# A change to a kernel

A Trainium2 kernel in raw Bass. Each change is traced through the code before it is run; then its result is given, and at the end why.

## The inputs

From the reference program:

~~~python
kernel_name = 'mk_adaln_d2_jaxref_r8_18d290'
~~~

The reference program's inputs, by name, type and shape:

~~~text
L0_attn_x: float32 [8, 512, 128]
L0_attn_Wq: float32 [128, 128]
L0_attn_Wk: float32 [128, 128]
L0_attn_Wv: float32 [128, 128]
L0_attn_Wo: float32 [128, 128]
L0_attn_Wg1: float32 [128, 8]
L0_attn_Wg2: float32 [8, 128]
L0_attn_ln_w: float32 [128]
L0_attn_ln_b: float32 [128]
L0_ffn_gate_w: float32 [9, 128]
L0_ffn_dyn_gate_w: float32 [8, 64, 128]
L0_ffn_dyn_up_w: float32 [8, 64, 128]
L0_ffn_dyn_down_w: float32 [8, 128, 64]
L0_ffn_sh_gate_w: float32 [1, 256, 128]
L0_ffn_sh_up_w: float32 [1, 256, 128]
L0_ffn_sh_down_w: float32 [1, 128, 256]
L0_c: float32 [8, 128]
L0_wmod: float32 [128, 768]
L1_attn_W_DQ: float32 [128, 32]
L1_attn_b_DQ: float32 [32]
L1_attn_W_UQ: float32 [32, 1024]
L1_attn_b_UQ: float32 [1024]
L1_attn_W_DKV: float32 [128, 32]
L1_attn_b_DKV: float32 [32]
L1_attn_W_UK: float32 [32, 1024]
L1_attn_b_UK: float32 [1024]
L1_attn_W_UV: float32 [32, 1024]
L1_attn_b_UV: float32 [1024]
L1_attn_W_QR: float32 [32, 256]
L1_attn_b_QR: float32 [256]
L1_attn_W_KR: float32 [128, 32]
L1_attn_b_KR: float32 [32]
L1_attn_W_O: float32 [1024, 128]
L1_attn_b_O: float32 [128]
L1_ffn_w1: float32 [512, 128]
L1_ffn_b1: float32 [512]
L1_ffn_w2: float32 [128, 512]
L1_ffn_b2: float32 [128]
L1_c: float32 [8, 128]
L1_wmod: float32 [128, 768]
~~~

## The kernel

This version passes the check below. Parts that the changes do not touch are left out, as marked.

~~~python
from contextlib import ExitStack
import numpy as np
import concourse.bass as bass
from concourse import mybir
F32 = mybir.dt.float32
F32R = mybir.dt.float32r
ALU = mybir.AluOpType
ACT = mybir.ActivationFunctionType
AX = mybir.AxisListType
P = 128
B, N, D = 8, 512, 128
T = N // P
HEADS0, HD0 = 16, 8
G0, J0 = 4, 4
EPS = 1e-5
SA, CA, SB, CB = range(4)
def steps(eng, step, late):
    step(0, 1, None, 0)
    with eng.Fori(0, (B - 2) // 2) as i:
        step(2 * i + 1, 2 * i + 2, 2 * i, 1)
        step(2 * i + 2, 2 * i + 3, 2 * i + 1, 0)
    step(B - 1, None, B - 2, 1)
    late(B - 1)
def apart(eng, passed):
    eng.sem_inc(passed, 1)
# ... lines 26 to 39 left out
class Linear:
    def __init__(self, m):
# ... lines 42 to 48 left out
        self.minus_half = m.sb("minus_half", [P, T])
# ... lines 50 to 61 left out
def prepare(nc, a, k, w):
    with ExitStack() as stack:
# ... lines 64 to 79 left out
        step, rows_ready = m.sem("gate_step"), m.sem("rows_ready")
        rows_stored = m.sem("rows_stored")
        with nc.Block() as block:
# ... lines 83 to 98 left out
            def _(eng):
                eng.memset(w.minus_half[:, :], -0.5)
# ... lines 101 to 127 left out
            def _(eng):
                cols = ps_col[:, 0:8 * B].rearrange("p (l c b) -> p l c b", l=2, c=4)
                eng.wait_ge(cols_done, 1)
                for n, plus in ((SA, 0.0), (CA, 1.0), (SB, 0.0), (CB, 1.0)):
                    eng.tensor_scalar(k.mods[:, :, n, :], cols[:, :, n, :], plus, None, ALU.add)
# ... lines 133 to 135 left out
                eng.tensor_scalar(gate_neg[:, :, :], rows, -1.0, None, ALU.mult).then_inc(step, 1)
                eng.wait_ge(step, 1)
                eng.scalar_tensor_tensor(gate_abs[:, :, :], rows, 0.25, gate_neg[:, :, :], ALU.max, ALU.max).then_inc(step, 1)
                eng.wait_ge(step, 2)
                eng.scalar_tensor_tensor(gate_rows[:, :, :], gate_sign[:, :, :], -1.0, gate_abs[:, :, :],
                                         ALU.add, ALU.mult).then_inc(rows_ready, 1)
                eng.wait_ge(spread_in, 16)
                eng.tensor_copy(w.spread[:, :, :, :], spread_raw[:, :, :, :])
def layer_norm_stats(eng, rows, stats, moments, stats_done, moments_done, passed, s):
    for t in range(T):
        last = eng.bn_stats(stats[:, t, :], rows(t))
    last.then_inc(stats_done, 1)
    eng.wait_ge(stats_done, s + 1)
    apart(eng, passed)
    for t in range(T):
        last = eng.bn_aggr(moments[:, t, :], stats[:, t, :])
    last.then_inc(moments_done, 1)
def linear_attention(nc, a, k, w):
    with ExitStack() as stack:
# ... lines 155 to 157 left out
        minus_half, v_heads, w_in, x_in, W_IN = w.minus_half, w.v_heads, w.w_in, w.x_in, w.W_IN
# ... lines 159 to 169 left out
        q_heads = m.sb("q_heads", [P, 2, G0, J0, N // 1], F32R)
        k_stack = m.sb("k_stack", [P, 2, G0, N], F32R)
        k_tok, v_tok = m.sb("k_tok", [P, 2, T, D]), m.sb("v_tok", [P, 2, T, D])
        gate = m.sb("gate", [P, 2, N])
        masked = m.sb("masked", [P, 4, 4 * P])
        state = m.sb("state", [P, D])
        gated = m.sb("gated", [P, N])
        stats2, moments2 = m.sb("stats2", [P, T, 6]), m.sb("moments2", [P, T, 2])
        var_eps2, rstd2, shift2 = m.sb("var_eps2", [P, T]), m.sb("rstd2", [P, T]), m.sb("shift2", [P, T])
        on, oT, wo_g = m.sb("on", [P, T, D]), m.sb("oT", [P, N]), m.sb("wo_g", [P, D])
        ps_t, ps_e, ps_o, ps_s, ps_y = m.ps("ps_t"), [m.ps("ps_e0"), m.ps("ps_e1")], m.ps("ps_o"), m.ps("ps_s"), m.ps("ps_y")
        ps_p = [m.ps("ps_p0"), m.ps("ps_p1")]
        S = m.sem
        wg_t, wg_c, wg_m, w_ready = S("wg_t"), S("wg_c"), S("wg_m"), S("w_ready")
        stats_done, moments_done, ve_done, rstd_done = S("stats_done"), S("moments_done"), S("ve_done"), S("rstd_done")
        xn_done, turned, hT_done, kT_turned, k_tok_done = S("xn_done"), S("turned"), S("hT_done"), S("kT_turned"), S("k_tok_done")
        filled, emptied = [S("filled0"), S("filled1")], [S("emptied0"), S("emptied1")]
        cos_done, sin_done, rot_done, hi_done, lo_done = S("cos_done"), S("sin_done"), S("rot_done"), S("hi_done"), S("lo_done")
        q_heads_v, q_heads_a, v_heads_done = S("q_heads_v"), S("q_heads_a"), S("v_heads_done")
        energy_done, masked_done, av_done = S("energy_done"), S("masked_done"), S("av_done")
        state_sum, state_done, o_done, gated_done = S("state_sum"), S("state_done"), S("o_done"), S("gated_done")
        o_turned, stats2_done, moments2_done, ve2_done, rstd2_done, shift2_done = (
            S("o_turned"), S("stats2_done"), S("moments2_done"), S("ve2_done"), S("rstd2_done"), S("shift2_done"))
        on_done, on_turned, oT_done, wo_g_done, y_done, x_done = (
            S("on_done"), S("on_turned"), S("oT_done"), S("wo_g_done"), S("y_done"), S("x_done"))
        USES = (6 + 2 * G0) // 2
        Q, Q_ROT, K, K_ROT, V, GATE, QS, KS = 0, 1, 2, 3, 4, 5, 6, 6 + G0
        def nth(n, s):
            return s * USES + n // 2 + 1
        with nc.Block() as block:
            @block.sync
            def _(eng):
                with eng.Fori(1, B) as s:
                    eng.wait_ge(x_in, s * 16)
                    w.load_x(eng, a, k, s)
            @block.gpsimd
            def _(eng):
                eng.wait_ge(w_in, W_IN)
                def norm_rstd(s):
                    eng.wait_ge(moments_done, s + 1)
                    apart(eng, k.passed)
# ... lines 211 to 218 stand in the diff
                        eng.tensor_tensor(act[n][:, :], act[n][:, :], cos[:, :], ALU.mult).then_inc(cos_done, 1)
                    for i, n in enumerate("qk"):
                        eng.wait_ge(hi_done, 2 * s + i + 1)
                        rot = qr[p] if n == "q" else kr
                        eng.tensor_tensor(lo[n][:, :], rot[:, :], hi[n][:, :].bitcast(F32), ALU.subtract).then_inc(lo_done, 1)
                    eng.wait_ge(emptied[0], nth(V, s))
                    apart(eng, k.passed)
                    for j in range(J0):
                        cols = lambda t: t.rearrange("p t (g j c) -> p t g j c", g=G0, j=J0)[:, :, :, j, :]
                        last = eng.tensor_copy(cols(v_heads[:, p, :, j, :]), cols(v_tok[:, p, :, :]))
# ... lines 229 to 245 stand in the diff
                eng.transpose(ps_t[0:8, 0:P], wg1[:, :], k.ident[:, :]).then_inc(wg_t, 1)
                eng.wait_ge(wg_c, 1)
                eng.matmul(ps_t[:, 0:D], wg1T[:, :], wg2[:, :], start=True, stop=True).then_inc(wg_m, 1)
                eng.wait_ge(w_ready, 2)
                def turn(s):
                    eng.wait_ge(xn_done, s + 1)
                    eng.wait_ge(k_tok_done, s)
                    for t in range(T):
                        last = eng.transpose(ps_t[:, t * P:(t + 1) * P], xn[:, t, :], k.ident[:, :])
                    last.then_inc(turned, 1)
                def project(s, n):
                    eng.wait_ge(hT_done, s + 1)
                    eng.wait_ge(emptied[n % 2], s * USES + n // 2)
                    if n == V:
                        for t in range(T):
                            last = eng.matmul(ps_p[0][:, t * P:(t + 1) * P], hT[:, t * P:(t + 1) * P], wv[:, :], start=True, stop=True)
                    else:
                        last = eng.matmul(ps_p[n % 2][:, :], {Q: wq, Q_ROT: wq_rot, K: wk, K_ROT: wk_rot, GATE: wg}[n][:, :], hT[:, :],
                                          start=True, stop=True)
                    last.then_inc(filled[n % 2], 1)
                def spread_parts(s, i):
                    name, first = (("q", QS), ("k", KS))[i]
                    eng.wait_ge(lo_done, 2 * s + i + 1)
                    for g in range(G0):
                        n = first + g
                        eng.wait_ge(emptied[n % 2], s * USES + n // 2)
                        eng.matmul(ps_p[n % 2][:, :], spread[:, 2 * i, g, :], hi[name][:, :], start=True, stop=False)
                        eng.matmul(ps_p[n % 2][:, :], spread[:, 2 * i + 1, g, :], lo[name][:, :],
                                   start=False, stop=True).then_inc(filled[n % 2], 1)
                def turn_k(s):
                    for t in range(T):
                        last = eng.transpose(ps_t[:, t * P:(t + 1) * P], kr[:, t * P:(t + 1) * P], k.ident[:, :])
                    last.then_inc(kT_turned, 1)
                def energy(s, p, n):
                    c, g = divmod(n, G0)
                    if c == 0:
                        if g < 3:
                            eng.wait_ge(q_heads_v, 3 * s + g + 1)
                        else:
                            eng.wait_ge(q_heads_a, s + 1)
                        eng.wait_ge(emptied[(KS + g) % 2], nth(KS + g, s))
# ... lines 287 to 294 left out
                        eng.wait_ge(gated_done, s)
                        eng.wait_ge(v_heads_done, s + 1)
                        eng.wait_ge(k_tok_done, s + 1)
                    if g == 0 and c > 0:
                        eng.wait_ge(state_done, s * 3 + c)
                        eng.matmul(ps_o[:, out], state[:, :], qr[p][:, out], start=True, stop=False,
                                   skip_group_check=True)
                    if g == 0 and c < T - 1:
                        eng.wait_ge(state_done, s * 3 + c)
                        eng.matmul(ps_s[:, 0:D], k_tok[:, p, c, :], v_tok[:, p, c, :], start=(c == 0),
                                   stop=(c == T - 2), skip_group_check=True).then_inc(state_sum, 1)
                    eng.wait_ge(masked_done, s * 16 + n + 1)
                    for j in range(J0):
                        last = eng.matmul(ps_o[32 * g:32 * g + 32, out], v_heads[:, p, c, j, 32 * g:32 * g + 32],
                                          masked[:, n % 4, j * P:(j + 1) * P], start=(c == 0 and j == 0),
                                          stop=(j == J0 - 1), skip_group_check=True)
                    last.then_inc(av_done, 1)
                def turn_gated(s):
                    eng.wait_ge(gated_done, s + 1)
                    eng.wait_ge(x_done, s)
                    for t in range(T):
                        last = eng.transpose(ps_y[:, t * P:(t + 1) * P], gated[:, t * P:(t + 1) * P], k.ident[:, :])
                    last.then_inc(o_turned, 1)
                def turn_normed(s):
                    eng.wait_ge(on_done, s + 1)
                    for t in range(T):
                        last = eng.transpose(ps_y[:, t * P:(t + 1) * P], on[:, t, :], k.ident[:, :])
                    last.then_inc(on_turned, 1)
                def product_out(s):
                    eng.wait_ge(oT_done, s + 1)
                    eng.wait_ge(wo_g_done, s + 1)
                    for t in range(T):
                        last = eng.matmul(ps_y[:, t * P:(t + 1) * P], oT[:, t * P:(t + 1) * P], wo_g[:, :],
                                          start=True, stop=True)
                    last.then_inc(y_done, 1)
                def step(s, front, late, p):
                    energy(s, p, 0)
                    energy(s, p, 1)
                    for n in range(16):
                        if n < 2:
                            values(s, p, n)
                        if n + 2 < 16:
# ... lines 337 to 352 stand in the diff
                        turn_k(front)
                def late(s):
                    turn_normed(s)
                    product_out(s)
                turn(0)
                for n in range(6):
                    project(0, n)
                spread_parts(0, 0)
                spread_parts(0, 1)
                turn_k(0)
                steps(eng, step, late)
            @block.scalar
            def _(eng):
                eng.wait_ge(wg_t, 1)
# ... lines 367 to 373 stand in the diff
                                   scale=k.mods[:, 0, CA, bass.ds(s, 1)], bias=k.mods[:, 0, SA, bass.ds(s, 1)]).then_inc(hT_done, 1)
                    def split(i):
                        eng.wait_ge(rot_done, 2 * s + i + 1)
                        rot = (qr[p], kr)[i]
                        eng.activation(hi["qk"[i]][:, :], rot[:, :], ACT.Copy).then_inc(hi_done, 1)
                    for n, name in enumerate(("q", "q_rot", "k", "k_rot")):
# ... lines 380 to 385 stand in the diff
                    eng.wait_ge(filled[1], nth(GATE, s))
                    eng.activation(gate[:, p, :], ps_p[1][:, :], ACT.Tanh, scale=0.5).then_inc(emptied[1], 1)
                    split(1)
                    eng.wait_ge(q_heads_v, 3 * s)
                    for g in range(G0):
                        n = QS + g
                        eng.wait_ge(filled[n % 2], nth(n, s))
                        if g == 3:
                            eng.wait_ge(q_heads_a, s)
                        eng.activation(q_stack[:, g, :], ps_p[n % 2][:, :], ACT.Copy).then_inc(emptied[n % 2], 1)
                    for g in range(G0):
                        n = KS + g
                        eng.wait_ge(filled[n % 2], nth(n, s))
                        eng.activation(k_stack[:, p, g, :], ps_p[n % 2][:, :], ACT.Copy).then_inc(emptied[n % 2], 1)
                    eng.wait_ge(kT_turned, s + 1)
                    eng.activation(k_tok[:, p, :, :].rearrange("p t d -> p (t d)"), ps_t[:, :], ACT.Copy).then_inc(k_tok_done, 1)
                    eng.wait_ge(emptied[1], nth(QS + 3, s))
                    eng.wait_ge(emptied[1], nth(QS + 3, s))
                    for j in range(J0):
                        last = eng.activation(q_heads[:, p, 3, j, :], q_stack[:, 3, :], ACT.Copy, scale=head_rows[:, j:j + 1])
                    last.then_inc(q_heads_a, 1)
                def late(s):
                    eng.wait_ge(shift2_done, s + 1)
                    eng.wait_ge(rstd2_done, s + 1)
                    for t in range(T):
                        last = eng.activation(on[:, t, :], ps_y[:, t * P:(t + 1) * P], ACT.Identity,
                                              scale=rstd2[:, t:t + 1], bias=shift2[:, t:t + 1])
                    last.then_inc(on_done, 1)
# ... lines 414 to 423 stand in the diff
            def _(eng):
                eng.wait_ge(w_in, W_IN)
                for src, rot in ((wq, wq_rot), (wk, wk_rot)):
                    for half in (0, 1):
                        of = lambda t, h: t[:, :].rearrange("p (n h r) -> p n h r", h=2, r=4)[:, :, h, :]
                        last = eng.tensor_copy(of(rot, half), of(src, 1 - half))
                last.then_inc(w_ready, 1)
                def norm_stats(s):
                    eng.wait_ge(x_in, s * 16 + 16)
                    layer_norm_stats(eng, lambda t: k.x[:, s, t, :], stats, moments, stats_done, moments_done, k.passed, s)
                def normalise(s):
                    eng.wait_ge(rstd_done, s + 1)
                    eng.wait_ge(turned, s)
                    for t in range(T):
                        last = eng.tensor_scalar(xn[:, t, :], k.x[:, s, t, :], moments[:, t, 0:1], rstd[:, t:t + 1],
                                                 ALU.subtract, ALU.mult)
                    last.then_inc(xn_done, 1)
                def times_sine(s, i):
                    name = "qk"[i]
                    eng.wait_ge(emptied[1], nth(2 * i + 1, s))
                    eng.tensor_tensor(act[name + "_rot"][:, :], act[name + "_rot"][:, :], sin[:, :], ALU.mult).then_inc(sin_done, 1)
                def rotate(s, p, i):
                    name = "qk"[i]
                    eng.wait_ge(sin_done, 2 * s + i + 1)
                    eng.wait_ge(cos_done, 2 * s + i + 1)
                    if name == "k":
                        eng.wait_ge(kT_turned, s)
                        eng.wait_ge(lo_done, 2 * s)
                    rot = qr[p] if name == "q" else kr
                    eng.tensor_tensor(rot[:, :], act[name][:, :], act[name + "_rot"][:, :], ALU.add).then_inc(rot_done, 1)
                def split_heads(s, p):
                    for g in range(3):
                        eng.wait_ge(emptied[g % 2], nth(QS + g, s))
                        for j in range(J0):
                            last = eng.tensor_scalar(q_heads[:, p, g, j, :], q_stack[:, g, :], head_rows[:, j:j + 1],
                                                     None, ALU.mult)
                        last.then_inc(q_heads_v, 1)
                def mask(s, n):
                    c, g = divmod(n, G0)
                    eng.wait_ge(energy_done, s * 16 + n + 1)
                    if n >= 4:
                        eng.wait_ge(av_done, s * 16 + n - 3)
                    eng.tensor_tensor(masked[:, n % 4, :].rearrange("p (j n) -> p j n", j=J0),
                                      ps_e[n % 2][:, :].rearrange("p (j n) -> p j n", j=J0),
                                      causal[:, :].unsqueeze(1).to_broadcast([P, J0, P]), ALU.mult).then_inc(masked_done, 1)
                    if g == 1 and c < T - 1:
                        eng.wait_ge(state_sum, s * 3 + c + 1)
                        eng.tensor_tensor(state[:, :], ps_s[:, 0:D], own_head[:, :], ALU.mult).then_inc(state_done, 1)
                def gate_out(s, p):
# ... lines 473 to 478 stand in the diff
                def add_out(s):
                    eng.wait_ge(y_done, s + 1)
                    xs = k.x[:, s, :, :].rearrange("p t d -> p (t d)")
                    eng.tensor_tensor(xs, ps_y[:, :], xs, ALU.add).then_inc(x_done, 1)
# ... lines 483 to 506 stand in the diff
                normalise(0)
                for i in range(2):
                    times_sine(0, i)
                    rotate(0, 0, i)
                split_heads(0, 0)
                steps(eng, step, late)
def pairs_of(eng, body):
    body(0, 0)
    with eng.Fori(0, (B - 2) // 2) as i:
        body(2 * i + 1, 1)
        body(2 * i + 2, 0)
    body(B - 1, 1)
def one_ahead(eng, body):
    body(0, 1, 0)
    with eng.Fori(0, (B - 2) // 2) as i:
        body(2 * i + 1, 2 * i + 2, 1)
        body(2 * i + 2, 2 * i + 3, 0)
    body(B - 1, None, 1)
def neighbours(eng, body):
    body(0, 1, 0, None)
    with eng.Fori(0, (B - 2) // 2) as i:
        body(2 * i + 1, 2 * i + 2, 1, 2 * i)
        body(2 * i + 2, 2 * i + 3, 0, 2 * i + 1)
    body(B - 1, None, 1, B - 2)
class Norm:
    def __init__(self, m, k, layer, shift, scale):
        tag = f"n{layer}{shift}_"
        self.k, self.layer, self.shift, self.scale = k, layer, shift, scale
        self.stats, self.moments = m.sb(tag + "stats", [P, 2, T, 6]), m.sb(tag + "moments", [P, 2, T, 2])
        self.var_eps, self.rstd = m.sb(tag + "var_eps", [P, 2, T]), m.sb(tag + "rstd", [P, 2, T])
        self.minus_half = m.sb(tag + "minus_half", [P, T])
        self.xn = m.sb(tag + "xn", [P, 2, T, D])
        self.power_ready = m.sem(tag + "power_ready")
        self.stats_done, self.moments_done = m.sem(tag + "stats_done"), m.sem(tag + "moments_done")
        self.ve_done, self.rstd_done = m.sem(tag + "ve_done"), m.sem(tag + "rstd_done")
        self.xn_done, self.turned, self.h_done = m.sem(tag + "xn_done"), m.sem(tag + "turned"), m.sem(tag + "h_done")
    def pool_setup(self, eng):
        eng.memset(self.minus_half[:, :], -0.5).then_inc(self.power_ready, 1)
        eng.wait_ge(self.power_ready, 1)
    def pool_rstd(self, eng, s, p):
        eng.wait_ge(self.moments_done, s + 1)
        apart(eng, self.k.passed)
        eng.tensor_scalar(self.var_eps[:, p, :], self.moments[:, p, :, 1], EPS, None, ALU.add).then_inc(self.ve_done, 1)
        eng.wait_ge(self.ve_done, s + 1)
        eng.tensor_tensor(self.rstd[:, p, :], self.var_eps[:, p, :], self.minus_half[:, :], ALU.pow).then_inc(self.rstd_done, 1)
    def vector_stats(self, eng, s, p):
# ... lines 553 to 556 left out
        apart(eng, self.k.passed)
# ... lines 558 to 657 left out
def route(nc, a, k, r, m, logits, weights):
    batches, ps_w, w_in, w_turned, w_done, w_low = weights
    S8 = [P, TILES, E_DYN]
    SKJ = [P, TILES, TOP_K, E_DYN]
    best, index, index_f = m.sb("r_best", S8), m.sb("r_index", S8, mybir.dt.uint32), m.sb("r_index_f", S8)
    negated, size = m.sb("r_negated", S8), m.sb("r_size", S8)
    apart, larger, close, expo = (m.sb(n, SKJ) for n in ("r_apart", "r_larger", "r_close", "r_expo"))
# ... lines 665 to 670 left out
    before = [m.sb("r_before0", [P, TILES + 1, E_DYN]), m.sb("r_before1", [P, TILES + 1, E_DYN])]
# ... lines 672 to 676 left out
    step = m.sem("r_step")
# ... lines 678 to 685 left out
    with nc.Block() as block:
# ... lines 687 to 713 left out
        def _(eng):
            eng.wait_ge(apart_done, 1)
            eng.activation(expo[:, :, :, :].rearrange("p t k j -> p (t k j)"),
                           apart[:, :, :, :].rearrange("p t k j -> p (t k j)"), ACT.Exp).then_inc(expo_done, 1)
# ... lines 718 to 725 left out
        def _(eng):
            steps = [0]
            def then(ins):
                steps[0] += 1
                ins.then_inc(step, 1)
                eng.wait_ge(step, steps[0])
# ... lines 732 to 734 left out
            eng.tensor_tensor(apart[:, :, :, :], over_k(best[:, :, :]), over_j(best[:, :, 0:TOP_K]), ALU.subtract).then_inc(apart_done, 1)
# ... lines 736 to 749 left out
            then(eng.scalar_tensor_tensor(flat4(close), flat4(larger), 2.0 * JITTER, flat4(apart), ALU.mult, ALU.add))
            eng.wait_ge(expo_done, 1)
            then(eng.scalar_tensor_tensor(flat4(larger), flat4(close), 0.0, flat4(expo), ALU.is_ge, ALU.mult))
            for j in range(TOP_K):
                last = eng.tensor_reduce(kept_sum[:, :, j], larger[:, :, j, j:E_DYN], AX.X, ALU.add)
            eng.tensor_reduce(whole[:, :], expo[:, :, 0, :], AX.X, ALU.add)
            for j in range(3):
                last = eng.tensor_reduce(head_sum[:, :, j], expo[:, :, 0, 0:j + 1], AX.X, ALU.add)
# ... lines 758 to 761 left out
            then(eng.tensor_reduce(total[:, :], slot_w[:, :, :], AX.X, ALU.add))
# ... lines 763 to 768 left out
            then(eng.tensor_reduce(rw[:, :, :], weighed[:, :, :, :].rearrange("p t k e -> p t e k"), AX.X, ALU.add))
# ... lines 770 to 774 left out
            while reach < TILES:
                src, dst = before[cur], before[1 - cur]
                eng.tensor_copy(dst[:, 1:reach + 1, :], src[:, 1:reach + 1, :])
                then(eng.tensor_tensor(dst[:, reach + 1:TILES + 1, :], src[:, reach + 1:TILES + 1, :],
                                       src[:, 1:TILES + 1 - reach, :], ALU.add))
                reach, cur = 2 * reach, 1 - cur
            then(eng.tensor_tensor(count[:, :, :], ps_in[:, 0:TILES * E_DYN].rearrange("p (t e) -> p t e", e=E_DYN),
                                   before[cur][:, 0:TILES, :], ALU.add))
            then(eng.scalar_tensor_tensor(fits[:, :, :], count[:, :, :], float(CAPACITY), mask[:, :, :], ALU.is_le, ALU.mult))
            eng.tensor_tensor(masked_l[:, :, :], logits[:, :, 0:E_DYN], fits[:, :, :], ALU.mult)
            then(eng.tensor_scalar(penalty[:, :, :], fits[:, :, :], -1.0, 1e30, ALU.add, ALU.mult))
            then(eng.tensor_tensor(masked_l[:, :, :], masked_l[:, :, :], penalty[:, :, :], ALU.add))
# ... lines 787 to 791 left out
            eng.tensor_reduce(dyn_sum[:, :], expo9[:, :, 0:E_DYN], AX.X, ALU.add)
            then(eng.tensor_reduce(all_sum[:, :], expo9[:, :, :], AX.X, ALU.add))
# ... lines 794 to 805 left out
def expert_layers(nc, a, k, r, raw):
    with ExitStack() as stack:
# ... lines 808 to 816 left out
        ps_y, ps_t = m.ps("e_ps_y"), m.ps("e_ps_t")
# ... lines 818 to 823 left out
        with nc.Block() as block:
# ... lines 825 to 830 left out
            def _(eng):
# ... lines 832 to 838 left out
                def body(s, nxt, p):
# ... lines 840 to 844 left out
                    eng.tensor_tensor(xs, scaled[:, p, :], xs, ALU.add).then_inc(x_done, 1)
# ... lines 846 to 848 left out
            def _(eng):
# ... lines 850 to 861 left out
                def turn_weights(s, p):
                    eng.wait_ge(pair_done, s + 1)
                    eng.wait_ge(stacked_done, s)
                    apart(eng, k.passed)
# ... lines 866 to 873 left out
                def down(s, u):
# ... lines 875 to 877 left out
                    for t in range(T):
                        last = eng.matmul(ps_y[:, t * P:(t + 1) * P], hidden[:, u % 2, t * P:(t + 1) * P], r.down[:, u, :],
# ... lines 880 to 914 left out
            def _(eng):
                eng.wait_ge(consts_in, 32)
                eng.tensor_copy(pick[:, :, :], pick_raw[:, :, :]).then_inc(ready, 1)
                def stack_parts(s, p):
                    eng.wait_ge(rounded_done, s + 1)
                    eng.scalar_tensor_tensor(stacked[:, p, :], rounded[:, p, :].bitcast(F32), low_rows[:, :], ps_t[0:64, :],
                                             ALU.mult, ALU.add).then_inc(stacked_done, 1)
# ... lines 922 to 932 left out
                def scale(s, p):
                    eng.wait_ge(down_done, s * UNITS + UNITS)
                    eng.tensor_tensor(scaled[:, p, :].rearrange("p (t d) -> p t d", t=T), ps_y[:, :].rearrange("p (t d) -> p t d", t=T),
# ... lines 936 to 1014 left out
def fold_latent(nc, a, k, w, raw):
    with ExitStack() as stack:
# ... lines 1017 to 1025 left out
        turned, copied, products, met_done, placed, step = (m.sem("f_" + n) for n in
                                                            ("turned", "copied", "products", "met_done", "placed", "step"))
        with nc.Block() as block:
# ... lines 1029 to 1057 left out
            def _(eng):
# ... lines 1059 to 1061 left out
                eng.tensor_copy(bias2_hi[:, :, :], bias2[:, :, :]).then_inc(step, 1)
# ... lines 1063 to 1066 left out
                eng.wait_ge(step, 1)
                eng.scalar_tensor_tensor(w.bias[:, :, :], bias2_hi[:, :, :].bitcast(F32), low2[:, :], bias2[:, :, :], ALU.mult, ALU.add)
# ... lines 1069 to 1071 left out
                eng.tensor_copy(rounded[:, :], ps["query"][:, :]).then_inc(step, 1)
                eng.wait_ge(step, 2)
                for copy in range(2):
                    eng.scalar_tensor_tensor(w.query[:, :, copy, :], rounded[:, :].bitcast(F32).rearrange("p (h c) -> p h c", h=H1), low_w[:, :],
                                             ps["query"][:, :].rearrange("p (h c) -> p h c", h=H1), ALU.mult, ALU.add)
                eng.wait_ge(placed, 2)
                eng.tensor_tensor(w.const[:, :], ps["const"][:, 0:D], b_o[:, :], ALU.add)
def latent_attention(nc, a, k, w):
    with ExitStack() as stack:
# ... lines 1081 to 1093 left out
        ps_v, ps_y = m.ps("a_ps_v"), m.ps("a_ps_y")
# ... lines 1095 to 1112 left out
        with nc.Block() as block:
            @block.gpsimd
            def _(eng):
# ... lines 1116 to 1122 left out
                def body(front, back, late, nxt, p):
                    if late is not None:
# ... lines 1125 to 1129 left out
                        eng.tensor_tensor(k.x[:, late, :, :], k.x[:, late, :, :],
                                          const_g[:, :].unsqueeze(1).to_broadcast([P, T, D]), ALU.add).then_inc(pre_done, 1)
                    for h in range(H1):
                        if h == 4 and nxt is not None:
                            norm.pool_rstd(eng, nxt, 1 - p)
                        if h == 7 and front is not None:
                            eng.wait_ge(emptied[TOP % 2], nth(TOP, front))
                            apart(eng, k.passed)
                            eng.dma_start(q_hi[DKV:DKV + 1, p, :, :].rearrange("o h (t n) -> o (h t) n", t=T),
                                          shift[:, :]).then_inc(shift_in, 16)
                        if back is not None and h < H1 - 1:
                            if h == RING:
                                eng.wait_ge(totals_done, back * 2 + 1)
                            for t in range(1, T):
# ... lines 1144 to 1146 left out
                                eng.tensor_tensor(expo_sum[:, h % RING, :], expo[:, h % RING, 0, :] if t == 1 else expo_sum[:, h % RING, :], expo[:, h % RING, t, :],
                                                  ALU.add).then_inc(added if t < T - 1 else summed, 1)
# ... lines 1149 to 1153 left out
            def _(eng):
                eng.wait_ge(pool_ready, 3)
                norm.tensor_turn(eng, ps_y, 0, 0)
# ... lines 1157 to 1207 left out
                def totals(s, quad):
# ... lines 1209 to 1211 left out
                    for j in range(4):
                        last = eng.matmul(ps_y[DC * j:DC * (j + 1), :], ones[:, :], expo_sum[:, (4 * quad + j) % RING, :],
                                          start=True, stop=True, skip_group_check=True)
                    last.then_inc(totals_done, 1)
                def output(s):
                    eng.wait_ge(mixed_done, s * 2 + 2)
                    eng.wait_ge(out_w_done, s + 1)
                    for t in range(T):
                        for g in range(2):
                            last = eng.matmul(ps_y[:, t * P:(t + 1) * P], mixedT[:, g, t * P:(t + 1) * P], out_w[:, g, :],
                                              start=(g == 0), stop=(g == 1))
                    last.then_inc(y_done, 1)
                def body(front, back, late, nxt, p):
                    if front is not None:
                        queries(front, p, 0)
                    for h in range(H1):
                        for t in range(T):
# ... lines 1229 to 1238 left out
                            if nxt is not None and (h, t) == (6, 2):
# ... lines 1240 to 1243 left out
                                norm.tensor_turn(eng, ps_y, nxt, 1 - p)
# ... lines 1245 to 1275 left out
            def _(eng):
                norm.scalar_modulate(eng, ps_y, hT[:, :], 0).then_inc(h_done, 1)
# ... lines 1278 to 1294 left out
                def keep_total(s, quad):
                    eng.wait_ge(totals_done, s * 2 + quad + 1)
                    eng.activation(total[:, quad, :], ps_y[:, :], ACT.Copy).then_inc(total_kept, 1)
                def body(front, back, late, nxt, p):
                    if front is not None:
                        query_hi(front, p, 0)
                    for h in range(H1):
                        for t in range(T):
# ... lines 1303 to 1314 left out
                            if nxt is not None and h == 7 and t == 1:
                                norm.scalar_modulate(eng, ps_y, hT[:, :], nxt).then_inc(h_done, 1)
# ... lines 1317 to 1328 left out
            def _(eng):
# ... lines 1330 to 1332 left out
                def latent_low(s, p):
                    eng.wait_ge(lat_hi_done, s + 1)
                    eng.scalar_tensor_tensor(q_lat[:, :], q_lat_hi[:, :].bitcast(F32), w.q_low[:, :], ps_f[LAT % 2][:, :],
                                             ALU.mult, ALU.add).then_inc(emptied[LAT % 2], 1)
# ... lines 1337 to 1340 left out
                def add_value_bias(s, p):
                    eng.wait_ge(filled[VALUE % 2], nth(VALUE, s))
                    eng.tensor_tensor(value[:, p, :, :], ps_f[VALUE % 2][:, 0:T * DC].rearrange("p (t c) -> p t c", t=T),
                                      w.kv_bias[:, :].unsqueeze(1).to_broadcast([P, T, DC]), ALU.add).then_inc(emptied[VALUE % 2], 1)
# ... lines 1345 to 1354 left out
                def add_output(s):
# ... lines 1356 to 1358 left out
                    eng.tensor_tensor(xs, ps_y[:, :], xs, ALU.add).then_inc(x_done, 1)
                def add_last(s):
                    h = H1 - 1
                    for t in range(1, T):
# ... lines 1363 to 1366 left out
                        eng.tensor_tensor(expo_sum[:, h % RING, :], expo[:, h % RING, 0, :] if t == 1 else expo_sum[:, h % RING, :],
                                          expo[:, h % RING, t, :], ALU.add).then_inc(last_added if t < T - 1 else last_summed, 1)
# ... lines 1369 to 1412 left out
def binarise(nc, a, k, w):
    with ExitStack() as stack:
# ... lines 1415 to 1423 left out
        with nc.Block() as block:
# ... lines 1425 to 1462 left out
            def _(eng):
                eng.wait_ge(sizes_done, 1)
                eng.tensor_reduce(sum1[:, :], size1[:, :, :], AX.X, ALU.add).then_inc(sums_done, 1)
                eng.wait_ge(sizes_done, 2)
                eng.tensor_reduce(sum2[:, :], size2[:, :], AX.X, ALU.add).then_inc(sums_done, 1)
# ... lines 1468 to 1472 left out
def feed_forward(nc, a, k, w, out):
    with ExitStack() as stack:
# ... lines 1475 to 1480 left out
        ps_up, ps_y, ps_h = [m.ps(f"d_ps_up{q}") for q in range(Q1)], [m.ps(f"d_ps_y{p}") for p in (0, 1)], m.ps("d_ps_h")
# ... lines 1482 to 1485 left out
        with nc.Block() as block:
# ... lines 1487 to 1493 left out
            def _(eng):
                norm.pool_setup(eng)
                norm.pool_rstd(eng, 0, 0)
                def body(s, nxt, p):
# ... lines 1498 to 1504 left out
                    eng.tensor_tensor(k.x[:, s, :, :], k.x[:, s, :, :],
                                      gate_b2[:, p, :].unsqueeze(1).to_broadcast([P, T, D]), ALU.add).then_inc(pre_done, 1)
                one_ahead(eng, body)
            @block.tensor
            def _(eng):
                norm.tensor_turn(eng, ps_h, 0, 0)
                def body(s, nxt, p):
# ... lines 1512 to 1516 left out
                    for q in range(Q1):
                        eng.wait_ge(gelu_done, s * Q1 + q + 1)
                        for t in range(T):
                            last = eng.matmul(ps_y[p][:, t * P:(t + 1) * P], hidden[:, p, q, t * P:(t + 1) * P], w.sign2T[:, q, :],
# ... lines 1521 to 1541 left out
            def _(eng):
# ... lines 1543 to 1548 left out
                def finish(s, p):
                    eng.wait_ge(y_done, s + 1)
                    eng.wait_ge(gates_done, s + 1)
                    eng.tensor_tensor(scaled[:, p, :].rearrange("p (t d) -> p t d", t=T), ps_y[p][:, :].rearrange("p (t d) -> p t d", t=T),
# ... lines 1553 to 1556 left out
                    eng.tensor_tensor(xs, scaled[:, p, :], xs, ALU.add).then_inc(x_done, 1)
# ... lines 1558 to 1567 left out
class Kept:
    def __init__(self, nc, m):
# ... lines 1570 to 1573 left out
        self.passed, self.gates_in = m.sem("passed"), m.sem("gates_in")
# ... lines 1575 to 1650 left out
~~~

## The check

Each version is built for the chip and then run in the instruction-level simulator with its race detector on. The run must end, and the outputs must be finite and agree with the reference within bounds. A version can fail by a data race, a semaphore race, a deadlock, NaN or inf, wrong values, a read of memory that it has not written, or a refusal by the build. The simulator fills memory that was never written with NaN and refuses most reads of bytes that still belong to an earlier tile. The race detector takes semaphore waits and drains, with what follows from them, as order. Queue order serves between TensorE's matmuls and transposes, except in the row-tile case below; on another engine it does not order a compute instruction's write after an earlier compute instruction's read, whatever the distance. It also counts as data races, when nothing orders them, two engines on one PSUM bank and 32-partition quadrant, reads included; two matmuls from different row tiles of one tiling mode into one bank and quadrant; and two Pool instructions in which different Q7 cores both read or both write the same 16 partitions, the cores being counted from each operand's start partition. A wait on an engine's compute instruction covers its earlier compute instructions. Most reads of SBUF or PSUM bytes last written under another tensor's name are refused, padding included.

## Change 1, to the kernel above

~~~diff
--- before.py
+++ after.py
@@ -211,8 +211,16 @@
                     eng.tensor_scalar(var_eps[:, :], moments[:, :, 1], EPS, None, ALU.add).then_inc(ve_done, 1)
                     eng.wait_ge(ve_done, s + 1)
                     eng.tensor_tensor(rstd[:, :], var_eps[:, :], minus_half[:, :], ALU.pow).then_inc(rstd_done, 1)
-                def front(s, p):
+                def late_rstd(s):
+                    eng.wait_ge(moments2_done, s + 1)
+                    apart(eng, k.passed)
+                    eng.tensor_scalar(var_eps2[:, :], moments2[:, :, 1], 4 * EPS, None, ALU.add).then_inc(ve2_done, 1)
+                    eng.wait_ge(ve2_done, s + 1)
+                    eng.tensor_tensor(rstd2[:, :], var_eps2[:, :], minus_half[:, :], ALU.pow).then_inc(rstd2_done, 1)
+                def front(s, p, late_of=None):
                     norm_rstd(s)
+                    if late_of is not None:
+                        late_rstd(late_of)
                     for i, n in enumerate("qk"):
                         bank = 2 * i
                         eng.wait_ge(emptied[0], nth(bank, s))
@@ -229,17 +237,14 @@
                     last.then_inc(v_heads_done, 1)
                 def step(s, front_of, late_of, p):
                     if front_of is not None:
-                        front(front_of, 1 - p)
+                        front(front_of, 1 - p, late_of)
+                    else:
+                        late_rstd(late_of)
                     eng.wait_ge(y_done, s)
                     eng.tensor_tensor(wo_g[:, :], wo[:, :], k.gates[:, s, 0, :], ALU.mult).then_inc(wo_g_done, 1)
-                    eng.wait_ge(moments2_done, s + 1)
-                    apart(eng, k.passed)
-                    eng.tensor_scalar(var_eps2[:, :], moments2[:, :, 1], 4 * EPS, None, ALU.add).then_inc(ve2_done, 1)
-                    eng.wait_ge(ve2_done, s + 1)
-                    eng.tensor_tensor(rstd2[:, :], var_eps2[:, :], minus_half[:, :], ALU.pow).then_inc(rstd2_done, 1)
                 front(0, 0)
                 eng.wait_ge(k.gates_in, 16)
-                steps(eng, step, lambda s: None)
+                steps(eng, step, late_rstd)
             @block.tensor
             def _(eng):
                 eng.wait_ge(w_in, W_IN)
@@ -337,16 +342,16 @@
                             energy(s, p, n + 2)
                         if n >= 2:
                             values(s, p, n)
-                        if late is not None and n == 4:
+                        if front is not None and n == 4:
+                            turn(front)
+                        if front is not None and 5 <= n < 11:
+                            project(front, n - 5)
+                        if late is not None and n == 10:
                             turn_normed(late)
-                        if late is not None and n == 6:
+                        if late is not None and n == 12:
                             product_out(late)
-                        if front is not None and n == 5:
-                            turn(front)
-                        if front is not None and 7 <= n < 13:
-                            project(front, n - 7)
-                    if front is not None:
-                        spread_parts(front, 0)
+                        if front is not None and n == 14:
+                            spread_parts(front, 0)
                     turn_gated(s)
                     if front is not None:
                         spread_parts(front, 1)
@@ -367,7 +372,7 @@
                 eng.activation(wg1T[:, :], ps_t[0:8, 0:P], ACT.Copy).then_inc(wg_c, 1)
                 eng.wait_ge(wg_m, 1)
                 eng.activation(wg[:, :], ps_t[:, 0:D], ACT.Copy).then_inc(w_ready, 1)
-                def front(s, p):
+                def front(s, p, late_of=None):
                     eng.wait_ge(turned, s + 1)
                     eng.wait_ge(filled[1], s * USES)
                     eng.activation(hT[:, :], ps_t[:, :], ACT.Identity,
@@ -380,6 +385,8 @@
                         eng.wait_ge(filled[n % 2], nth(n, s))
                         eng.wait_ge(rot_done, 2 * s)
                         eng.activation(act[name][:, :], ps_p[n % 2][:, :], ACT.Silu).then_inc(emptied[n % 2], 1)
+                    if late_of is not None:
+                        late(late_of)
                     eng.wait_ge(filled[0], nth(V, s))
                     eng.activation(v_tok[:, p, :, :].rearrange("p t d -> p (t d)"), ps_p[0][:, :], ACT.Copy).then_inc(emptied[0], 1)
                     split(0)
@@ -414,10 +421,10 @@
                     eng.wait_ge(on_turned, s + 1)
                     eng.activation(oT[:, :], ps_y[:, :], ACT.Identity, scale=lnw[:, :], bias=lnb[:, :]).then_inc(oT_done, 1)
                 def step(s, front_of, late_of, p):
-                    if late_of is not None:
+                    if front_of is not None:
+                        front(front_of, 1 - p, late_of)
+                    else:
                         late(late_of)
-                    if front_of is not None:
-                        front(front_of, 1 - p)
                 front(0, 0)
                 steps(eng, step, late)
             @block.vector
@@ -473,6 +480,9 @@
                     eng.wait_ge(av_done, s * 16 + 16)
                     eng.wait_ge(o_turned, s)
                     eng.scalar_tensor_tensor(gated[:, :], gate[:, p, :], 1.0, ps_o[:, :], ALU.add, ALU.mult).then_inc(gated_done, 1)
+                def late_stats(s):
+                    eng.wait_ge(o_turned, s + 1)
+                    layer_norm_stats(eng, lambda t: ps_y[:, t * P:(t + 1) * P], stats2, moments2, stats2_done, moments2_done, k.passed, s)
                 def late_shift(s):
                     eng.wait_ge(rstd2_done, s + 1)
                     eng.scalar_tensor_tensor(shift2[:, :], moments2[:, :, 0], -1.0, rstd2[:, :], ALU.mult, ALU.mult).then_inc(shift2_done, 1)
@@ -483,24 +493,25 @@
                 def step(s, front, late, p):
                     for n in range(16):
                         mask(s, n)
-                        if late is not None and n == 0:
-                            late_shift(late)
                         if front is not None and n == 1:
                             norm_stats(front)
-                        if front is not None and n == 4:
+                        if late is not None and n == 4:
+                            late_stats(late)
+                        if late is not None and n == 6:
+                            late_shift(late)
+                        if front is not None and n == 3:
                             normalise(front)
-                        if late is not None and n == 8:
+                        if late is not None and n == 14:
                             add_out(late)
-                        if front is not None and n in (10, 13):
-                            times_sine(front, n // 13)
-                        if front is not None and n in (12, 15):
-                            rotate(front, 1 - p, n // 15)
+                        if front is not None and n in (8, 11):
+                            times_sine(front, n // 11)
+                        if front is not None and n in (9, 12):
+                            rotate(front, 1 - p, n // 12)
                     gate_out(s, p)
                     if front is not None:
                         split_heads(front, 1 - p)
-                    eng.wait_ge(o_turned, s + 1)
-                    layer_norm_stats(eng, lambda t: ps_y[:, t * P:(t + 1) * P], stats2, moments2, stats2_done, moments2_done, k.passed, s)
                 def late(s):
+                    late_stats(s)
                     late_shift(s)
                     add_out(s)
                 norm_stats(0)
~~~

### Trace

1. Hunks, in order.
 - Pool: the `var_eps2`/`rstd2` block becomes `late_rstd(s)`. It is called inside `front` after `norm_rstd`, or alone at the last step, or as the final `late`. Touches `moments2_done`, `ve2_done`, `rstd2_done`.
 - Tensor: `turn` to n=4, `project` to n=5..10, `turn_normed` to n=10, `product_out` to n=12, `spread_parts(front, 0)` to n=14. Banks ps_t, ps_p, ps_y.
 - Scalar: `late(late_of)` moves inside `front`, between the four Silus and the V copy.
 - Vector: `late_stats(s)` leaves the end of step s for n=4 of step s+1. `late_shift` goes to 6, `normalise` to 3, `add_out` to 14, sines to 8 and 11, rotates to 9 and 12. `late` starts with `late_stats`.

2. Pool counts. `steps` calls step(0,1,None), then (1,2,0), (2,3,1) … (6,7,5), then (7,None,6), then late(7). `late_rstd` runs for none, 0, 1 … 5, 6 and 7: eight increments in order, so `wait_ge(ve2_done, s + 1)` matches. `else: late_rstd(late_of)` is reached only with late_of=6, never None. Vector calls `late_stats` for 0..6 in steps 1..7 and for 7 in `late`, also eight. Counts agree.

3. Names. Scalar `front` calls `late`, defined below it; the first call, `front(0, 0)`, comes after both definitions and has late_of None. In Vector the step parameter `late` is only a number there. Indices: 8//11=0, 11//11=1, 9//12=0, 12//12=1. The build sees no new operand.

4. Does a middle step (s=3, front 4, late 2) lock? Tensor n=4: `turn(4)` waits `xn_done` 5, given by `normalise` at Vector n=3. That needs `rstd_done` 5 from Pool, whose `norm_rstd(4)` needs `moments_done` 5 from Vector n=1. Pool reaches it after wo_g of step 2, which waits `y_done` 2, and product_out(1) in Tensor step 2 gives that. `turn` also waits `k_tok_done` 4, from the end of step 2. It clears.

5. Vector n=4: `late_stats(2)` waits `o_turned` 3, from turn_gated(2) at the end of Tensor step 2. Pool's `late_rstd(2)` then has `moments2_done` 3, and Vector n=6 `late_shift(2)` gets `rstd2_done` 3. Pool has no other wait on another engine between. Masks 5 and 6 need energies issued at Tensor n=3 and 4; n=4 issues energy 6 before `turn`. This link closes.

6. Scalar against Tensor. Scalar waits for the four Silus, filled at Tensor n=5..8, then `late(2)`: shift2 and rstd2 are there, `on` is written, then it waits `on_turned` 3. Tensor gets to `turn_normed(2)` at n=10 after V (n=9) and GATE (n=10). V waits `emptied[0]` = 4*7+2 = 30, which the K Silu meets; GATE waits `emptied[1]` = 30, which the K_ROT Silu meets. Both precede `late` on Scalar, so no V drain is needed to reach `turn_normed`. Had project 4 or 5 needed V drained there would be a cycle; `emptied[n % 2], s * USES + n // 2` shows not.

7. Tensor n=12: `product_out(2)` waits `oT_done` 3, given by Scalar after `on_turned`, and `wo_g_done` 3, from Pool's step 2. Pool now has wo_g(3) last, waiting `y_done` 3, which this very product gives; product_out(3) is a step later. No cycle.

8. Tensor n=14: `spread_parts(4, 0)` waits `lo_done` 9. Pool needs `hi_done` 9; Scalar's `split(0)` needs `rot_done` 9 from Vector n=9. For parts 8 and 9, `emptied` must reach 4*7+4 = 32, so Scalar must drain QS and QS+1, after `split(1)`, which waits `rot_done` 10 from Vector n=12. Vector n=12 needs mask 12, with energy 12 issued at Tensor n=10 and, for n>=4, `av_done` 3*16+9 from earlier values. The rotate needs `cos_done` 10 and `lo_done` 8, both available. Scalar's `q_heads_v` 12 was made by split_heads(3) in step 2. So Tensor does not wait for its own later values(15).

9. Vector n=14: `add_out(2)` waits `y_done` 3, given at Tensor n=12, which needs mask 12 only. Then `turn_gated(3)` waits `x_done` 3 and `gated_done` 4; mask 15 and values(15) precede. The unprinted part of `energy` is unchanged; if it waits on the mask two tiles back, that mask is already issued in each case above.

10. Step 7: no front; Scalar `late(6)`, Tensor n=10 and 12 serve it, Pool does late_rstd(6), wo_g(7) after `y_done` 7, late_rstd(7). Tensor `late(7)` needs `wo_g_done` 8 and `on_done` 8. Vector `late(7)` runs stats, shift, add. It ends. Step 0 has `x_done` 0 and no late part.

11. Is ps_y shared by two accesses at once? Sequence for late 2: turn_gated(2), o_turned, bn_stats; moments2_done, rstd2_done, shift2_done; Scalar `on` reads; on_done; turn_normed; oT read; oT_done; product_out; y_done; add_out; x_done; turn_gated(3). Each arrow is a semaphore and each engine's earlier reads are covered by its later increment. One chain throughout, so the PSUM skill's bank-by-quadrant collision does not arise.

12. Write after read on one engine. `stats2` rewritten by bn_stats(2): its last reader bn_aggr(1) incremented `moments2_done`, Pool waited for it, and Vector then waited `rstd2_done` in late_shift(1). `moments2`: late_shift(1) read it; Vector later waited `y_done` 2, which follows shift2_done through Scalar and Tensor. `rstd2` and `shift2`: Scalar's `on` read precedes `y_done` 2, before late_stats(2). Pool's `var_eps2`: the old pow is covered because Vector waited `rstd2_done` before the new `moments2_done`. All ordered.

13. Earlier writes. `xn` at n=3: `wait_ge(turned, s)`. `qr[1 - p]` at n=9: readers are Tensor values of step s-1, covered by `energy_done` of step s, and the older hi and lo, covered through `lo_done` into Tensor. `kr` at n=12: `kT_turned` and `lo_done` waits stay. `act`: Silus wait `rot_done` 2*s.

14. `hT` for 4 is written after `turned` 5, past all project(3) reads. `v_tok` and `gate` of the same parity: Scalar waits `filled` of Tensor step 3, and Tensor has by then waited `v_heads_done` and `gated_done` of step 2. `hi`, and `lo` through `emptied`, follow the same Tensor order. ps_t: turn after `k_tok_done`, turn_k after Scalar read it for `hT`, which `hT_done` gave to project.

15. `spread_parts` between values(14) and values(15) uses ps_p, while values accumulate in ps_o. The PSUM skill confines a start's bit clearing to its own bank, so the ps_o sums survive.

16. Semaphores: each reordered wait counts increments of a single engine in program order; `passed` has no wait in the printed lines. late_rstd opens with a wait and `apart`, as the moved block did.

17. Weighing: no cycle, unordered pair or miscount is found. The riskiest access is Vector's bn_stats of ps_y within the next step, closed by `wait_ge(x_done, s)` before turn_gated and `wait_ge(on_done, s + 1)` before turn_normed. The forecast is that the version passes; the residual risk is in the omitted energy lines.

Verdict before the run: it passes the check (chance of passing: 87 in 100).

### Result

The version passed the check.

## Why change 1 passed

A near version deadlocked:

~~~text
DeadlockException: Deadlock detected!
simulate(): machine quiescent with 31 timeline(s) still parked — deadlock:
  Core 0: PL waits for DVE, DVE waits for PL.
  The program has branches, so an instruction said to be still to come may never run.
  Core 0: PL is stuck at I-217 (EventSemaphore, just before kernel.py:237): moments2_done (Sem150) is 0 and must be >= 1. DVE I-1893 (BNStatsAggregate, kernel.py:151) would add 1, but comes 16 instructions after I-1873, where DVE is stuck; 3 more instructions would add to it.
  Core 0: DVE is stuck at I-1873 (EventSemaphore, just before kernel.py:437): rstd_done (Sem123) is 2 and must be >= 3. PL I-234 (TensorTensor, kernel.py:2
~~~

From that version to this one (the hunks that bear on the fault; 4 others are left out):

~~~diff
--- before.py
+++ after.py
@@ -212,6 +212,14 @@
                     eng.wait_ge(ve_done, s + 1)
                     eng.tensor_tensor(rstd[:, :], var_eps[:, :], minus_half[:, :], ALU.pow).then_inc(rstd_done, 1)
-                def front(s, p):
+                def late_rstd(s):
+                    eng.wait_ge(moments2_done, s + 1)
+                    apart(eng, k.passed)
+                    eng.tensor_scalar(var_eps2[:, :], moments2[:, :, 1], 4 * EPS, None, ALU.add).then_inc(ve2_done, 1)
+                    eng.wait_ge(ve2_done, s + 1)
+                    eng.tensor_tensor(rstd2[:, :], var_eps2[:, :], minus_half[:, :], ALU.pow).then_inc(rstd2_done, 1)
+                def front(s, p, late_of=None):
                     norm_rstd(s)
+                    if late_of is not None:
+                        late_rstd(late_of)
                     for i, n in enumerate("qk"):
                         bank = 2 * i
@@ -230,15 +238,12 @@
                 def step(s, front_of, late_of, p):
                     if front_of is not None:
-                        front(front_of, 1 - p)
+                        front(front_of, 1 - p, late_of)
+                    else:
+                        late_rstd(late_of)
                     eng.wait_ge(y_done, s)
                     eng.tensor_tensor(wo_g[:, :], wo[:, :], k.gates[:, s, 0, :], ALU.mult).then_inc(wo_g_done, 1)
-                    eng.wait_ge(moments2_done, s + 1)
-                    apart(eng, k.passed)
-                    eng.tensor_scalar(var_eps2[:, :], moments2[:, :, 1], 4 * EPS, None, ALU.add).then_inc(ve2_done, 1)
-                    eng.wait_ge(ve2_done, s + 1)
-                    eng.tensor_tensor(rstd2[:, :], var_eps2[:, :], minus_half[:, :], ALU.pow).then_inc(rstd2_done, 1)
                 front(0, 0)
                 eng.wait_ge(k.gates_in, 16)
-                steps(eng, step, lambda s: None)
+                steps(eng, step, late_rstd)
             @block.tensor
             def _(eng):
~~~

The risk was a cycle between Pool and Vector. Vector now runs `late_stats(late)` at n == 4 of the following step, behind `normalise(front)` at n == 3, which waits `rstd_done` for the next batch. So Pool must issue that batch's `norm_rstd` before it waits on `moments2_done`. Here `front` calls `norm_rstd(s)` first and `late_rstd(late_of)` second, and step 0 passes late_of None.

The near version kept the `moments2_done` wait at the end of Pool's `step`, with index s. After `front(1, …)` and `wo_g` of step 0, Pool waits for `moments2_done` >= 1. Vector gives that only in step 1, after `normalise(2)`, which needs `rstd_done` >= 3. Pool's `norm_rstd(2)` is in step 1, behind the blocked wait. The message shows this: Pool needs `moments2_done` 1 and finds 0; Vector needs `rstd_done` 3 and finds 2; the aggregate that would increment lies 16 instructions further on.

In the kernel before the change, Vector ran the statistics at the end of step s itself, so the same Pool wait was met without step s+1.

The deciding rule comes from code and message: each engine's stream stops at an unmet wait.

On a chip. No chip run of this version is shown, and a pass in the simulator leaves that open.

The trace in hindsight. The forecast was right. Steps 4 and 5 decide it: they place `norm_rstd(4)` before `late_rstd(2)` on Pool, and `normalise(4)` at n=3 before `late_stats(2)` at n=4 on Vector.

Step 9's "which needs mask 12 only" is false as worded: `product_out(2)` also waits for `oT_done` 3 and `wo_g_done` 3, as step 7 says; the conclusion stands.

The recounted values 30 and 30 for V and GATE, 32 for parts 8 and 9, and 57 for `av_done` agree with the code.

Step 17 names the `ps_y` statistics as riskiest, though the near version failed at the Pool ordering.

Steps 9 and 17 leave the omitted `energy` lines open; the pass settles that doubt for the simulator.

To carry over. When one engine's producer block moves into the next loop step, check that the consumer's wait moves too, and that the consumer first issues whatever the producer's engine waits for ahead of that block.
